# A change to a kernel

A Trainium2 kernel in raw Bass. Each change is traced through the code before it is run; then its result is given, and at the end why.

## The inputs

From the reference program:

~~~python
kernel_name = 'mk_lm_tower_d2_tok_ids1024_r4_f1807c'
~~~

The reference program's inputs, by name, type and shape:

~~~text
x: int32 [2, 1024]
L0_tok_emb: float32 [8000, 256]
L0_tok_Wq: float32 [256, 256]
L0_tok_bq: float32 [256]
L0_tok_Wk: float32 [256, 256]
L0_tok_bk: float32 [256]
L0_tok_Wv: float32 [256, 256]
L0_tok_bv: float32 [256]
L0_tok_Wo: float32 [256, 256]
L0_tok_bo: float32 [256]
L0_attn_Wq: float32 [256, 256]
L0_attn_bq: float32 [256]
L0_attn_Wk: float32 [256, 256]
L0_attn_bk: float32 [256]
L0_attn_Wv: float32 [256, 256]
L0_attn_bv: float32 [256]
L0_attn_Wo: float32 [256, 256]
L0_attn_bo: float32 [256]
L0_attn_Wqs: float32 [3, 16]
L0_attn_bqs: float32 [3]
L0_attn_Wks: float32 [3, 16]
L0_attn_bks: float32 [3]
L0_attn_Wvs: float32 [3, 16]
L0_attn_bvs: float32 [3]
L0_attn_temp: float32 []
L0_ffn_clip_x: float32 [1]
L0_ffn_clip_down: float32 [1]
L0_ffn_w_gate: float32 [704, 256]
L0_ffn_w_up: float32 [704, 256]
L0_ffn_w_down: float32 [256, 704]
L1_attn_norm_weight: float32 [256]
L1_attn_router_w: float32 [8, 256]
L1_attn_router_b: float32 [8]
L1_attn_w_hg: float32 [8, 512, 256]
L1_attn_w_out: float32 [8, 256, 256]
L1_ffn_Wqkv: float32 [6, 256, 3072]
L1_ffn_q_scale: float32 [6, 64]
L1_ffn_k_scale: float32 [6, 64]
L1_ffn_Wo: float32 [6, 1024, 256]
L1_ffn_ln_g: float32 [6, 256]
L1_ffn_ln_b: float32 [6, 256]
L1_ffn_W1: float32 [6, 256, 1364]
L1_ffn_b1: float32 [6, 1364]
L1_ffn_W2: float32 [6, 682, 256]
L1_ffn_b2: float32 [6, 256]
~~~

## The kernel

This version passes the check below. Parts that the changes do not touch are left out, as marked.

~~~python
from contextlib import ExitStack
import numpy as np
import concourse.bass as bass
from concourse import mybir
P = 128
D = 256
BATCH = 2
SEQ = 1024
TOK = BATCH * SEQ
TILES = TOK // P
QT = SEQ // P
DC = D // P
CH = 512
CHUNKS = TOK // CH
HEADS = 16
HD = D // HEADS
VOCAB = 8000
ITERS = BATCH * HEADS
VW = 32
# ... lines 20 to 27 left out
class Core:
    def __init__(self, nc, ctx, ins, out):
        self.nc, self.ctx, self.ins, self.out = nc, ctx, ins, out
        self.n = 0
    def sem(self, name):
        self.n += 1
        return self.nc.alloc_semaphore(name=f"{name}_{self.n}")
    def sb(self, ctx, name, shape, dt=F32):
        self.n += 1
        return ctx.enter_context(self.nc.sbuf_tensor(f"{name}_{self.n}", shape, dt))
def wait(eng, sem, value):
    if isinstance(value, int) and value <= 0:
# ... lines 40 to 46 stand in the diff
    qs, ks = at
    for blk in range(4):
# ... lines 49 to 55 stand in the diff
        idf = c.sb(ctx, "idf", [P, 2, TILES])
        row = c.sb(ctx, "row", [P, TILES], I32)
        XT = c.sb(ctx, "XT", [P, 2, DC, CH])
        wq = c.sb(ctx, "wq", [P, 2, DC, D])
        wv = c.sb(ctx, "wv", [P, DC, D])
        bqk = c.sb(ctx, "bqk", [P, 2, DC])
# ... lines 62 to 78 stand in the diff
                with nc.allow_non_contiguous_dma(reason="token ids, 8 KB once, and bias columns"):
                    sp.dma_start(ids[:, :], ins["x"].rearrange("b (t p) -> p (b t)", p=P)).then_inc(ids_loaded, 16)
                    sp.dma_start(c.ident[:, :], ins["identity"]).then_inc(ident_loaded, 16)
                    for i, name in enumerate(("q", "k")):
                        sp.dma_start(wq[:, i, :, :], ins[f"L0_tok_W{name}_T"].rearrange("(k p) n -> p k n", p=P)).then_inc(qk_loaded, 16)
                        sp.dma_start(bqk[:, i, :], ins[f"L0_tok_b{name}"].rearrange("(k p) -> p k", p=P)).then_inc(qk_loaded, 16)
                    sp.dma_start(wv[:, :, :], ins["L0_tok_Wv_T"].rearrange("(k p) n -> p k n", p=P)).then_inc(v_loaded, 16)
# ... lines 86 to 108 stand in the diff
                for t in range(TILES):
                    pool.indirect_dma_start(
                        out=c.X[:, t, :], out_offset=None, in_=ins["L0_tok_emb"],
                        in_offset=bass.IndirectOffsetOnAxis(ap=row[:, t:t + 1], axis=0)).then_inc(gathered[t // PAIR], 16)
            @block.tensor
            def _(pe):
                def turn(g):
# ... lines 116 to 119 left out
                    for i in range(PAIR):
                        for k in range(DC):
                            mm = pe.transpose(c.PS[:, g % 2, (PAIR * k + i) * P:(PAIR * k + i + 1) * P],
                                              c.X[:, PAIR * g + i, k * P:(k + 1) * P], c.ident[:, :])
                    mm.then_inc(turned, 1)
                def query_key(n):
                    ch, which, m = units[n]
# ... lines 127 to 129 left out
                    wait(pe, qk_high, n - 1)
                    for k in range(DC):
                        mm = pe.matmul(c.PS[:, 4 + n % 2, :], wq[:, which, k, m * P:(m + 1) * P], XT[:, ch % 2, k, :],
                                       start=(k == 0), stop=(k == DC - 1))
                    mm.then_inc(qk_done, 1)
# ... lines 135 to 147 left out
                for ch in range(CHUNKS):
                    for u in range(4):
                        query_key(4 * ch + u)
                        if u in (0, 2) and ch + 1 < CHUNKS:
# ... lines 152 to 155 left out
            def _(act):
                act.wait_ge(ident_loaded, 16)
                nothing = c.ident[:, :].rearrange("p (o f) -> p o f", o=1).to_broadcast([P, RING * SEQ // P, P])
                act.activation(qs[:, :, :].rearrange("p r (a f) -> p (r a) f", f=P), nothing, ACT.Copy, scale=0.0).then_inc(cleared, 1)
                act.activation(ks[:, :, :].rearrange("p r (a f) -> p (r a) f", f=P), nothing, ACT.Copy, scale=0.0).then_inc(cleared, 1)
                act.wait_ge(scaled, 1)
                for n, (ch, which, m) in enumerate(units):
                    bias = bqs[:, m:m + 1] if which == 0 else bqk[:, 1, m:m + 1]
# ... lines 164 to 172 stand in the diff
                dve.tensor_copy(idf[:, 0, :], ids[:, :]).then_inc(id_step, 1)
                dve.wait_ge(id_step, 1)
                dve.tensor_scalar(idf[:, 1, :], idf[:, 0, :], 0.0, float(VOCAB), ALU.is_lt, ALU.mult).then_inc(id_step, 1)
# ... lines 176 to 179 left out
                def take(g):
                    dve.wait_ge(turned, g + 1)
                    if g >= 4:
                        dve.wait_ge(qk_done, 4 * (g // 2 - 1))
                        dve.wait_ge(v_done, 2 * (g // 2 - 1))
                    at = (g % 2) * PAIR * P
                    dve.tensor_copy(XT[:, (g // 2) % 2, :, at:at + PAIR * P],
                                    c.PS[:, g % 2, :].rearrange("p (k t) -> p k t", k=DC)).then_inc(taken, 1)
# ... lines 188 to 194 stand in the diff
                    dve.tensor_tensor(V[:, b * HEADS:(b + 1) * HEADS, q:q + PAIR, 0:HD].rearrange("p h q d -> p q h d"),
                                      c.PS[:, 6 + g % 2, :].rearrange("p (q h d) -> p q h d", q=PAIR, h=HEADS),
                                      bv[:, :, :].rearrange("p (o h) d -> p o h d", o=1).to_broadcast([P, PAIR, HEADS, HD]), ALU.add).then_inc(v_out, 1)
                dve.memset(V[:, :, :, HD:HD + 1], 1.0)
                dve.memset(V[:, :, :, HD + 1:VW], 0.0)
# ... lines 200 to 206 left out
                for ch in range(CHUNKS):
                    for u in range(4):
                        if u in (1, 3) and ch + 1 < CHUNKS:
                            take(2 * ch + 2 + u // 2)
                        split(4 * ch + u)
                        if u in (1, 3):
                            add_bias(2 * ch + u // 2)
# ... lines 214 to 219 stand in the diff
def load_spin_weights(c, sp, s):
    ins, pre, loaded = c.ins, "L0_attn", s["loaded"]
    for i, name in enumerate(("q", "k")):
        sp.dma_start(s["wq"][:, i, :, :], ins[f"{pre}_W{name}_T"].rearrange("(k p) n -> p k n", p=P)).then_inc(loaded, 16)
        sp.dma_start(s["bqk"][:, i, :], ins[f"{pre}_b{name}"].rearrange("(k p) -> p k", p=P)).then_inc(loaded, 16)
    sp.dma_start(s["wv"][:, :, :], ins[f"{pre}_Wv_T"].rearrange("(k p) n -> p k n", p=P)).then_inc(loaded, 16)
    sp.dma_start(s["bv"][:, :, :], ins[f"{pre}_bv"].rearrange("(o h d) -> o h d", o=1, h=HEADS).to_broadcast([P, HEADS, HD])).then_inc(loaded, 16)
    sp.dma_start(s["factor"][:, :], ins[f"{pre}_temp"].rearrange("(o d) -> o d", o=1).to_broadcast([P, 1])).then_inc(loaded, 16)
    sp.dma_start(s["stacks"][:, :, :, :], ins["spin_w"].rearrange("s (k p) n -> p s k n", p=P)).then_inc(loaded, 16)
    sp.dma_start(s["sbias"][:, :], ins["spin_b"]).then_inc(loaded, 16)
    sp.dma_start(s["bqk"][:, 2, :], ins[f"{pre}_bv"].rearrange("(k p) -> p k", p=P)).then_inc(loaded, 16)
# ... lines 231 to 237 stand in the diff
        CT = c.sb(ctx, "CT", [P, 2, DC, PAIR * P])
        XT = c.sb(ctx, "XT", [P, 2, DC, CH])
        stats = c.sb(ctx, "stats", [P, TILES, 6])
        moments = c.sb(ctx, "moments", [P, TILES, 2])
        shifted = c.sb(ctx, "shifted", [P, TILES])
# ... lines 243 to 270 stand in the diff
            @block.sync
            def _(sp):
# ... lines 273 to 304 stand in the diff
                pool.wait_ge(power_set, 1)
                for ch in range(CHUNKS):
# ... lines 307 to 312 left out
            def _(pe):
                def turn(kind, g):
                    at = turns.index((kind, g))
                    if at >= 2:
                        before, g2 = turns[at - 2]
                        pe.wait_ge(c_taken if before == "c" else x_taken, g2 + 1)
                    if kind == "x":
                        pe.wait_ge(normed, PAIR * g + PAIR)
                    for i in range(PAIR):
                        t = PAIR * g + i
                        for k in range(DC):
                            src = c.X[:, t, k * P:(k + 1) * P] if kind == "x" else context[:, t % QT, t // QT * D + k * P:t // QT * D + (k + 1) * P]
                            mm = pe.transpose(c.PS[:, at % 2, (PAIR * k + i) * P:(PAIR * k + i + 1) * P], src, c.ident[:, :])
                    mm.then_inc(c_turned if kind == "c" else x_turned, 1)
# ... lines 327 to 334 left out
                def query_key(n):
                    ch, which, m = units[n]
                    pe.wait_ge(x_taken, 2 * ch + 2)
                    wait(pe, qk_high, n - 1)
                    for k in range(DC):
                        mm = pe.matmul(c.PS[:, 4 + n % 2, :], s["wq"][:, which, k, m * P:(m + 1) * P], XT[:, ch % 2, k, :],
                                       start=(k == 0), stop=(k == DC - 1))
                    mm.then_inc(qk_done, 1)
# ... lines 343 to 360 left out
                    mm.then_inc(fold_done, 1)
                def spin(ch, i):
# ... lines 363 to 384 stand in the diff
                    out_projection(2 * ch)
                    out_projection(2 * ch + 1)
                out_chunk(0)
                out_chunk(1)
                pe.wait_ge(s["loaded"], 16 * SPIN_LOADS)
# ... lines 390 to 406 left out
            def _(act):
# ... lines 408 to 411 left out
                def take_x(g):
                    act.wait_ge(x_turned, g + 1)
                    if g >= 4:
                        ch = g // 2 - 2
                        act.wait_ge(qk_done, 4 * ch + 4)
# ... lines 417 to 419 left out
                    act.activation(XT[:, (g // 2) % 2, :, at:at + PAIR * P],
                                   c.PS[:, turn_bank("x", g), :].rearrange("p (k t) -> p k t", k=DC), ACT.Copy).then_inc(x_taken, 1)
                def take_query_key(n):
                    ch, which, m = units[n]
                    bias = bqs[:, m:m + 1] if which == 0 else s["bqk"][:, 1, m:m + 1]
# ... lines 425 to 443 stand in the diff
                take_x(1)
                take_context(4)
# ... lines 446 to 461 left out
            def _(dve):
                def add_output(g):
                    dve.wait_ge(projected, g + 1)
                    dve.tensor_tensor(c.H[:, PAIR * g:PAIR * g + PAIR, :], c.PS[:, 2, :].rearrange("p (t d) -> p t d", t=PAIR),
                                      w["bo"][:, :].rearrange("p (o d) -> p o d", o=1).to_broadcast([P, PAIR, D]), ALU.add).then_inc(added, 1)
                def count(ch):
                    for t in range(4 * ch, 4 * ch + 4):
                        dve.wait_ge(added, t // PAIR + 1)
                        dve.bn_stats(stats[:, t, :], c.H[:, t, :]).then_inc(counted, 1)
# ... lines 471 to 473 left out
                def norm(ch):
                    dve.wait_ge(rstd_ready, ch + 1)
                    for t in range(4 * ch, 4 * ch + 4):
                        dve.tensor_scalar(c.X[:, t, :], c.H[:, t, :], moments[:, t, 0:1], rstd[:, t:t + 1],
                                          ALU.subtract, ALU.mult).then_inc(normed, 1)
# ... lines 479 to 485 stand in the diff
                    dve.tensor_tensor(V[:, b * HEADS:(b + 1) * HEADS, q:q + PAIR, 0:HD].rearrange("p h q d -> p q h d"),
# ... lines 487 to 515 stand in the diff
                    count(ch)
                out_chunk(0)
                dve.wait_ge(s["loaded"], 16 * SPIN_LOADS)
# ... lines 519 to 530 left out
                norm(2)
                out_chunk(3)
                project_chunk(1)
# ... lines 534 to 539 stand in the diff
        V = c.sb(outer, "V", [P, ITERS, QT, VW])
        qs = c.sb(outer, "q_stack", [P, RING, SEQ], F32R)
        ks = c.sb(outer, "k_stack", [P, RING, SEQ], F32R)
        context = c.sb(outer, "context", [P, QT, ITERS * HD])
# ... lines 544 to 546 left out
        spin = outer.enter_context(ExitStack())
        s["wq"], s["wv"] = c.sb(spin, "spin_wq", [P, 2, DC, D]), c.sb(spin, "spin_wv", [P, DC, D])
        s["bqk"], s["bv"] = c.sb(spin, "spin_bqk", [P, 3, DC]), c.sb(spin, "spin_bv", [P, HEADS, HD])
        s["raw"] = c.sb(spin, "spin_raw", [P, 3, DC, D])
# ... lines 551 to 570 stand in the diff
    return m
def attend(c, V, qs, ks, scratch, loaded, context, rows, beside):
    nc = c.nc
    HALVES = SEQ // CH
    UNITS = HALVES * QT
    QUARTERS = 4
# ... lines 577 to 579 left out
    ctx = ExitStack()
    vh = c.sb(ctx, "v_head", [P, RING, QT, VW])
# ... lines 582 to 593 left out
    row_loaded = [c.sem(f"row_loaded{r}") for r in range(RING)]
# ... lines 595 to 609 left out
    def over_heads(eng, step, last, others):
        for t in range(RING):
# ... lines 612 to 614 left out
        with eng.Fori(1, ITERS // RING) as turn:
            for u in range(RING):
                step(turn * RING + u, u, turn)
        for t in range(ITERS // RING * RING, ITERS + last):
            if t in others:
                others[t](eng)
            step(t, t % RING, t // RING)
    def stage(t, u, turn, lag):
        if isinstance(t, int) and not 0 <= t - lag < ITERS:
            return None
        return t - lag, (u - lag) % RING, (turn if u >= lag else turn - 1)
    with nc.Block() as block:
        @block.sync
        def _(sp):
            def load(h):
                it, r, turn = h
                wait(sp, st_done, UNITS * (it - RING) + UNITS)
                stack_loads(c, sp, (qs, ks), scratch, it, r, rows, loaded)
            def place_row(h):
                it, r, turn = h
                sp.wait_ge(row_taken, it + 1)
                sp.dma_start(qs[P - 1:P, r, :].rearrange("o (a t) -> o a t", a=QT).bitcast(F32),
# ... lines 637 to 645 left out
        def _(pool):
            def take_values(h):
                it, r, turn = h
                wait(pool, pv_done, 2 * (it - RING) + 2)
                pool.tensor_copy(vh[:, r, :, :], V[:, bass.ds(it, 1), :, :].rearrange("p o q v -> p (o q) v")).then_inc(v_taken, 1)
# ... lines 651 to 656 left out
        def _(pe):
            def score_for_max(h, k):
                it, r, turn = h
                q, half = k // 2, k % 2
                if k == 0:
                    pe.wait_ge(loaded[r], 128 * turn + 128)
# ... lines 663 to 768 left out
        def _(act):
            def take_row(h):
                it, r, turn = h
                act.wait_ge(row_done, it + 1)
                if not isinstance(it, int) or it >= 2:
                    act.wait_ge(row_loaded[(r - 2) % RING], 16 * (turn if r >= 2 else turn - 1) + 16)
# ... lines 775 to 780 left out
            def exponential(h, k):
# ... lines 782 to 785 left out
                act.activation(probs[:, k // 2, (k % 2) * CH:(k % 2 + 1) * CH], ST(r, k), ACT.Exp).then_inc(exp_done, 1)
# ... lines 787 to 813 left out
        def _(dve):
            def maximum(h, k):
# ... lines 816 to 819 left out
                dve.tensor_reduce(maxima[:, k // 2, k % 2:k % 2 + 1], SM(r, k), AX.X, ALU.max).then_inc(sm_maxed, 1)
            def row_maxima(h):
# ... lines 822 to 824 left out
                dve.tensor_reduce(neg_max[:, r % 2, :], maxima[:, :, :], AX.X, ALU.max, negate=True).then_inc(max_ready, 1)
            def invert(h):
# ... lines 827 to 830 left out
                dve.reciprocal(recip[:, :].rearrange("p (c g o) -> p c g o", c=2, g=QUARTERS), view[:, :, :, HD:HD + 1]).then_inc(ctx_recip, 1)
            def finish(h):
# ... lines 833 to 836 left out
                by = recip[:, :].rearrange("p (c g o) -> p c g o", c=2, g=QUARTERS).to_broadcast([P, 2, QUARTERS, HD])
                dve.tensor_tensor(out, view[:, :, :, 0:HD], by, ALU.mult).then_inc(ctx_done, 1)
# ... lines 839 to 875 left out
IC = (INNER0 + P - 1) // P
# ... lines 877 to 882 left out
class QuantisedWeights:
    def __init__(self, c, ctx, shared):
# ... lines 885 to 899 left out
        self.cleared, self.loaded, self.biased = c.sem("ffn_cleared"), c.sem("ffn_loaded"), c.sem("h_biased")
# ... lines 901 to 903 left out
    def load(self, c, sp):
        full = IC - 1
        sp.wait_ge(self.cleared, 1)
        for w, name in enumerate(("L0_ffn_w_gate", "L0_ffn_w_up")):
            sp.dma_start(self.wide[:, w, 0:full, :], c.ins[name][0:full * P, :].rearrange("(j p) d -> p j d", p=P)).then_inc(self.loaded, 16)
            sp.dma_start(self.wide[0:INNER0 - full * P, w, full, :], c.ins[name][full * P:INNER0, :]).then_inc(self.loaded, 16)
        sp.dma_start(self.down[:, :, :], c.ins["L0_ffn_w_down"].rearrange("(m p) n -> p m n", p=P)).then_inc(self.loaded, 16)
        with c.nc.allow_non_contiguous_dma(reason="two clip factors"):
            for i, name in enumerate(("L0_ffn_clip_x", "L0_ffn_clip_down")):
                sp.dma_start(self.clips[:, i, 0:1], c.ins[name].rearrange("(o d) -> o d", o=1).to_broadcast([P, 1])).then_inc(self.loaded, 16)
# ... lines 914 to 917 left out
    def exponent(self, c, act):
        act.wait_ge(self.loaded, 16 * 7)
        act.activation(self.clips[:, :, 1], self.clips[:, :, 0], ACT.Exp, scale=-1.0).then_inc(self.clip_exp, 1)
    def round(self, c, dve):
        up, dsc, inv, clips = self.up_scale, self.dsc, self.inv, self.clips
        link = chained(dve, self.step)
        dve.wait_ge(self.loaded, 16 * 7)
        dve.tensor_reduce(up[:, :, :], self.wide[:, :, :, :], AX.X, ALU.max, apply_absolute_value=True).then_inc(self.step, 1)
        dve.tensor_reduce(dsc[:, 0, :], self.down[:, :, :], AX.X, ALU.max, apply_absolute_value=True).then_inc(self.step, 1)
# ... lines 927 to 942 left out
def join_outputs(c, context, wo, m):
    nc = c.nc
    gate_banks = [(w, j0, k) for w in range(2) for k in range(DC) for j0 in range(0, IC, 4)]
    with ExitStack() as ctx:
# ... lines 947 to 963 left out
        with nc.Block() as block:
# ... lines 965 to 1031 left out
            def _(act):
# ... lines 1033 to 1036 left out
                def take_gate(n):
# ... lines 1038 to 1040 left out
                    act.activation(m.gateT[:, w, k, at:end], c.PS[:, 4 + n % 2, 0:CH // 2].bitcast(BF16)[:, 0:end - at], ACT.Copy).then_inc(w_taken, 1)
# ... lines 1042 to 1053 left out
                for w in range(2):
                    act.activation(wq[:, w, :, :], m.wide[:, w, :, :], ACT.Copy, bias=-MAGIC).then_inc(w_rounded, 1)
                    take_context(2 + w)
                act.activation(dq[:, :, :], m.down[:, :, :], ACT.Copy, bias=-MAGIC).then_inc(w_rounded, 1)
# ... lines 1058 to 1070 left out
            def _(dve):
                def add_output(g):
                    dve.wait_ge(projected, g + 1)
                    at = slice(PAIR * g, PAIR * g + PAIR)
                    dve.tensor_tensor(c.H[:, at, :], c.PS[:, 2 + g % 2, :].rearrange("p (t d) -> p t d", t=PAIR), c.H[:, at, :], ALU.add).then_inc(added, 1)
                def count(ch):
                    for t in range(4 * ch, 4 * ch + 4):
                        dve.wait_ge(added, t // PAIR + 1)
                        dve.bn_stats(stats[:, t, :], c.H[:, t, :]).then_inc(counted, 1)
# ... lines 1080 to 1115 left out
def feed_forward(c, m, x):
    nc, ins = c.nc, c.ins
    E = EXPERTS
    with ExitStack() as ctx:
# ... lines 1120 to 1146 left out
        x_clipped, x_magic, x_rounded, x_turned, x_taken = c.sem("x_clipped"), c.sem("x_magic"), c.sem("x_rounded"), c.sem("x_turned"), c.sem("x_taken")
# ... lines 1148 to 1153 left out
        units = [(ch, j) for ch in range(CHUNKS) for j in range(IC)]
# ... lines 1155 to 1435 left out
def recurrence(c, x, spilled):
    nc = c.nc
    E = EXPERTS
    with ExitStack() as ctx:
# ... lines 1440 to 1453 left out
        mixed_in, multiplied, summed = c.sem("mixed_in"), c.sem("multiplied"), c.sem("summed")
# ... lines 1455 to 1458 left out
        units = [(b, k) for b in range(BATCH) for k in range(DC)]
# ... lines 1460 to 1462 left out
        with nc.Block() as block:
# ... lines 1464 to 1565 left out
            def _(dve):
                def mix(n):
                    b, o = units[n]
                    dst = x.mixed[:, b, :, :].rearrange("p k (w i) -> p k w i", w=2)[:, :, :, o * P:(o + 1) * P]
                    for e in range(E):
                        if n == 0:
                            dve.wait_ge(x.hg_loaded[e], 16)
                        src = x.whg[:, e, :, :].rearrange("p k (w i) -> p k w i", w=2)[:, :, :, o * P:(o + 1) * P]
# ... lines 1574 to 1616 left out
LIN = LH * LD
# ... lines 1618 to 1624 left out
GATE_AT = 64
def local_layers(c, spilled):
    nc, ins = c.nc, c.ins
    with ExitStack() as ctx:
        Y = c.X
        H = c.sb(ctx, "H_back", [P, TILES, D])
        V = c.sb(ctx, "V", [P, 2, LIN])
# ... lines 1632 to 1745 left out
        with nc.Block() as block:
            @block.sync
            def _(sp):
# ... lines 1749 to 1839 left out
                first = (0, 0, 0)
# ... lines 1841 to 1977 left out
            def _(pe):
# ... lines 1979 to 2017 left out
                def scores(tile, u):
                    n, j, ly = tile
                    first = j % QT == 0
# ... lines 2021 to 2162 left out
            def _(act):
# ... lines 2164 to 2177 left out
                def take_qk(tile, w, half):
# ... lines 2179 to 2184 left out
                    src = wide("qk"[w], half, j)
# ... lines 2186 to 2200 left out
                def take_k(tile, half):
# ... lines 2202 to 2204 left out
                    src = turned("kt", half, j).rearrange("p (i t) -> p i t", i=4)
# ... lines 2206 to 2224 left out
                def exponentials(tile, q):
# ... lines 2226 to 2228 left out
                    for i in range(4):
                        h = 4 * q + i
                        src = probs[:, h, :]
                        ins_ = act.activation(probs[:, h, :], src, ACT.Exp, bias=neg[:, h:h + 1], accum_out=psum_[:, h:h + 1])
                    ins_.then_inc(exp_done[q], 1)
                def gelu(tile, part):
# ... lines 2235 to 2242 left out
                    else:
                        act.activation(hg[:, 4, :], bank[:, 0:P], ACT.Gelu, bias=b1[:, W2C + 4:W2C + 5])
                        ins_ = act.activation(hg[0:TAIL1, 5, :], bank[GATE_AT:GATE_AT + TAIL1, 2 * P:3 * P], ACT.Gelu,
                                              bias=b1[GATE_AT:GATE_AT + TAIL1, W2C + 5:W2C + 6])
# ... lines 2247 to 2291 left out
            def _(dve):
# ... lines 2293 to 2338 left out
                def maxima(tile, q):
# ... lines 2340 to 2342 left out
                    src = probs[:, 4 * q:4 * q + 4, :]
# ... lines 2344 to 2480 left out
def program(nc, ins, out):
    with ExitStack() as ctx:
        c = Core(nc, ctx, ins, out)
        c.PS = ctx.enter_context(nc.psum_tensor("PS", [P, 8, CH], F32))
        c.ident = c.sb(ctx, "ident", [P, P])
        c.identb = c.sb(ctx, "identb", [P, P], BF16)
        c.X = c.sb(ctx, "X", [P, TILES, D])
        spilled = nc.dram_tensor("spilled", (P, TILES, D), F32, kind="Internal").ap()
        with ExitStack() as first:
            c.H = c.sb(first, "H", [P, TILES, D])
            shared = c.sb(first, "shared", [P, 6 * CH])
# ... lines 2492 to 2499 left out
def rotary_tables():
    half = np.arange(0, LD, 2, dtype=np.float32)
# ... lines 2502 to 2507 left out
    scale = base[None, :].astype(np.float64) ** power[:, None].astype(np.float64)
    scale = np.concatenate([scale, scale], -1)
# ... lines 2510 to 2512 left out
def layouts(inputs):
# ... lines 2514 to 2522 left out
    spin_w, spin_b = np.zeros((5, HEADS, HD, 3, 32), np.float32), np.zeros((3, 32, 5), np.float32)
    for s, (w, order) in enumerate((("q", (0, 1, 2)), ("k", (1, 2, 0)), ("k", (2, 0, 1)), ("v", (1, 2, 0)), ("v", (2, 0, 1)))):
        for comp, source in enumerate(order):
# ... lines 2526 to 2540 left out
    qs, ks = a["L1_ffn_q_scale"], a["L1_ffn_k_scale"]
# ... lines 2542 to 2559 left out
def kernel(**inputs):
# ... lines 2561 to 2564 left out
    ins = {k: nc.dram_tensor(f"in_{k}", v.shape, mybir.dt.from_np(v.dtype), kind="ExternalInput").ap()
# ... lines 2566 to 2570 left out
~~~

## The check

Each version is built for the chip and then run in the instruction-level simulator with its race detector on. The run must end, and the outputs must be finite and agree with the reference within bounds. A version can fail by a data race, a semaphore race, a deadlock, NaN or inf, wrong values, a read of memory that it has not written, or a refusal by the build. The simulator fills memory that was never written with NaN and refuses most reads of bytes that still belong to an earlier tile.

## Change 1, to the kernel above

~~~diff
--- before.py
+++ after.py
@@ -40,7 +40,8 @@
         return
     eng.wait_ge(sem, value)
 RING = 6
-EARLY = 5
+OUT_RING = 4
+EARLY = 2
 HPC = P // HD
 PAIR = 2
 def stack_loads(c, eng, at, scratch, it, r, rows, loaded):
@@ -49,7 +50,7 @@
         for dst, part in ((qs, blk // 2), (ks, 2 + blk % 2)):
             eng.dma_start(dst[32 * blk:32 * blk + rows, r, :].bitcast(F32),
                           scratch[part, bass.ds(it, 1), 0:rows, :].rearrange("o r s -> (o r) s")).then_inc(loaded[r], 16)
-def token_projections(c, V, qs, ks, scratch, loaded, w, spin_w):
+def token_projections(c, V, qs, ks, scratch, loaded, w, spin_w, stored):
     nc, ins = c.nc, c.ins
     with ExitStack() as ctx:
         ids = c.sb(ctx, "ids", [P, TILES], I32)
@@ -62,17 +63,16 @@
         bqs = c.sb(ctx, "bqs", [P, DC])
         bv = c.sb(ctx, "bv", [P, HEADS, HD])
         whole = c.sb(ctx, "whole", [P, 2, CH])
-        high = c.sb(ctx, "high", [P, 2, CH], F32R)
-        low = c.sb(ctx, "low", [P, 2, CH], F32R)
+        high, low = (c.H[:, 8 * i:8 * i + 8, :].rearrange("p t d -> p (t d)").rearrange("p (n t) -> p n t", n=OUT_RING).bitcast(F32R) for i in range(2))
         ids_loaded, ident_loaded, id_step = c.sem("ids_loaded"), c.sem("ident_loaded"), c.sem("id_step")
         qk_loaded, v_loaded, wo_loaded = c.sem("qk_loaded"), c.sem("v_loaded"), c.sem("wo_loaded")
         gathered = [c.sem(f"gathered{g}") for g in range(TILES // PAIR)]
         cleared, scaled, ident_ready = c.sem("cleared"), c.sem("scaled"), c.sem("identb_ready")
         turned, taken = c.sem("x_turned"), c.sem("x_taken")
         qk_done, qk_whole, qk_high, qk_low = c.sem("qk_done"), c.sem("qk_whole"), c.sem("qk_high"), c.sem("qk_low")
-        stored = [c.sem("stored0"), c.sem("stored1")]
         v_done, v_out = c.sem("v_done"), c.sem("v_out")
         units = [(ch, which, m) for ch in range(CHUNKS) for which in range(2) for m in range(DC)]
+        late = []
         with nc.Block() as block:
             @block.sync
             def _(sp):
@@ -86,23 +86,25 @@
                     sp.dma_start(bv[:, :, :], ins["L0_tok_bv"].rearrange("(o h d) -> o h d", o=1, h=HEADS).to_broadcast([P, HEADS, HD])).then_inc(v_loaded, 16)
                     load_output_weights(c, sp, "L0_tok", w, wo_loaded)
                     load_spin_weights(c, sp, spin_w)
-                for n, (ch, which, m) in enumerate(units):
+                def store(sp, n):
+                    ch, which, m = units[n]
                     b, off = ch // 2, (ch % 2) * CH
                     it0 = b * HEADS + m * HPC
                     for half, (src, ready) in enumerate(((high, qk_high), (low, qk_low))):
                         sp.wait_ge(ready, n + 1)
                         sp.dma_start(scratch[2 * which + half, it0:it0 + HPC, 0:HD, off:off + CH],
-                                     src[:, n % 2, :].bitcast(F32)).then_inc(stored[n % 2], 16)
-                    r = n - (len(units) - 1 - EARLY)
-                    if 0 <= r < EARLY:
+                                     src[:, n % OUT_RING, :].bitcast(F32)).then_inc(stored[n % OUT_RING], 16)
+                for n in range(len(units) - 1):
+                    store(sp, n)
+                    r = {9: 0, 11: 1}.get(n)
+                    if r is not None:
                         if r == 0:
                             sp.wait_ge(cleared, 3)
-                            for u in range(2):
-                                sp.wait_ge(stored[u], 32 * len(units) // 4)
+                            for u in range(OUT_RING):
+                                sp.wait_ge(stored[u], 16 * len(units) // OUT_RING)
                         stack_loads(c, sp, (qs, ks), scratch, r, r, HD, loaded)
-                for u in range(2):
-                    sp.wait_ge(stored[u], 32 * len(units) // 2)
                 sp.wait_ge(wo_loaded, 32)
+                late.append(lambda sp: store(sp, len(units) - 1))
             @block.gpsimd
             def _(pool):
                 pool.wait_ge(id_step, 4)
@@ -164,9 +166,9 @@
                     by = 0.25 if which == 0 else 1.0
                     act.wait_ge(qk_done, n + 1)
                     wait(act, qk_low, n - 1)
-                    wait(act, stored[n % 2], 32 * (n // 2))
+                    wait(act, stored[n % OUT_RING], 32 * (n // OUT_RING))
                     act.activation(whole[:, n % 2, :], c.PS[:, 4 + n % 2, :], ACT.Identity, bias=bias, scale=by).then_inc(qk_whole, 1)
-                    act.activation(high[:, n % 2, :], c.PS[:, 4 + n % 2, :], ACT.Identity, bias=bias, scale=by).then_inc(qk_high, 1)
+                    act.activation(high[:, n % OUT_RING, :], c.PS[:, 4 + n % 2, :], ACT.Identity, bias=bias, scale=by).then_inc(qk_high, 1)
             @block.vector
             def _(dve):
                 dve.wait_ge(ids_loaded, 16)
@@ -188,7 +190,7 @@
                 def split(n):
                     dve.wait_ge(qk_whole, n + 1)
                     dve.wait_ge(qk_high, n + 1)
-                    dve.tensor_tensor(low[:, n % 2, :], whole[:, n % 2, :], high[:, n % 2, :].bitcast(F32), ALU.subtract).then_inc(qk_low, 1)
+                    dve.tensor_tensor(low[:, n % OUT_RING, :], whole[:, n % 2, :], high[:, n % OUT_RING, :].bitcast(F32), ALU.subtract).then_inc(qk_low, 1)
                 def add_bias(g):
                     b, q = PAIR * g // QT, PAIR * g % QT
                     dve.wait_ge(v_done, g + 1)
@@ -214,6 +216,12 @@
                     if ch == 0:
                         dve.wait_ge(cleared, 2)
                         dve.memset(ks[96:P, :, :].bitcast(F32), 1.0).then_inc(cleared, 1)
+        def last_store(sp):
+            for store in late:
+                store(sp)
+            for u in range(OUT_RING):
+                sp.wait_ge(stored[u], 32 * len(units) // OUT_RING)
+        return last_store
 def load_output_weights(c, sp, pre, w, loaded):
     sp.dma_start(w["wo"][:, :, :], c.ins[f"{pre}_Wo_T"].rearrange("(k p) n -> p k n", p=P)).then_inc(loaded, 16)
     sp.dma_start(w["bo"][:, :], c.ins[f"{pre}_bo"].rearrange("(o d) -> o d", o=1).to_broadcast([P, D])).then_inc(loaded, 16)
@@ -231,7 +239,8 @@
     for i, name in enumerate(("q", "k", "v")):
         sp.dma_start(s["raw"][:, i, :, :], ins[f"{pre}_W{name}"].rearrange("(k p) n -> p k n", p=P)).then_inc(loaded, 16)
 SPIN_LOADS = 13
-def spin_projections(c, V, qs, ks, scratch, loaded, context, w, s, shared):
+SPIN_RING = 3
+def spin_projections(c, V, qs, ks, scratch, loaded, context, w, s, shared, after):
     nc, ins = c.nc, c.ins
     spins = 5
     with ExitStack() as ctx:
@@ -243,28 +252,30 @@
         power = c.sb(ctx, "power", [P, TILES])
         rstd = c.sb(ctx, "rstd", [P, TILES])
         bqs = c.sb(ctx, "bqs", [P, DC])
-        whole, high, low = (shared[:, 2 * CH * i:2 * CH * (i + 1)].rearrange("p (n t) -> p n t", n=2) for i in range(3))
-        high, low = high.bitcast(F32R), low.bitcast(F32R)
+        whole = c.sb(ctx, "whole", [P, 2, CH])
+        high, low = (shared[:, SPIN_RING * CH * i:SPIN_RING * CH * (i + 1)].rearrange("p (n t) -> p n t", n=SPIN_RING).bitcast(F32R) for i in range(2))
         folded = c.sb(ctx, "folded", [P, spins, DC, 96])
         fold_bias = c.sb(ctx, "fold_bias", [96, spins])
         five = c.sb(ctx, "five", [96, spins, CH])
-        products = c.sb(ctx, "products", [96, 2, CH])
-        cross = c.sb(ctx, "cross", [96, CH])
         s_high = c.sb(ctx, "s_high", [96, 2, CH], F32R)
         s_low = c.sb(ctx, "s_low", [96, 2, CH], F32R)
+        last_high, last_low = (c.X[0:96, 4 * i:4 * i + 4, :].rearrange("p t d -> p (t d)").rearrange("p (n t) -> p n t", n=2).bitcast(F32R) for i in range(2))
         power_set, scaled, wo_loaded, empty_stored = c.sem("power_set"), c.sem("scaled"), c.sem("wo_loaded"), c.sem("empty_stored")
         c_turned, c_taken, projected, added = c.sem("c_turned"), c.sem("c_taken"), c.sem("projected"), c.sem("added")
         counted, moments_ready, shift_done, rstd_ready, normed = c.sem("counted"), c.sem("moments_ready"), c.sem("shift_done"), c.sem("rstd_ready"), c.sem("normed")
         x_turned, x_taken = c.sem("x_turned"), c.sem("x_taken")
-        qk_done, qk_whole, qk_high, qk_low = c.sem("qk_done"), c.sem("qk_whole"), c.sem("qk_high"), c.sem("qk_low")
-        stored = [c.sem("stored0"), c.sem("stored1")]
+        qk_done, qk_whole = c.sem("qk_done"), c.sem("qk_whole")
+        qk_high, qk_low, spin_split, spin_stored, stored = (after[n] for n in ("qk_high", "qk_low", "spin_split", "spin_stored", "stored"))
+        late = []
         v_done, v_out, fold_done, fold_out = c.sem("v_done"), c.sem("v_out"), c.sem("fold_done"), c.sem("fold_out")
         spin_done, spin_out, multiplied, crossed = c.sem("spin_done"), c.sem("spin_out"), c.sem("multiplied"), c.sem("crossed")
-        spin_high, spin_split, spin_stored = c.sem("spin_high"), c.sem("spin_split"), c.sem("spin_stored")
+        spin_high = c.sem("spin_high")
         units = [(ch, which, m) for ch in range(CHUNKS) for which in range(2) for m in range(DC)]
         origin = (0, 1, 1, 2, 2)
         turns = [("c", 0), ("c", 1), ("c", 2), ("c", 3), ("x", 0), ("x", 1), ("c", 4), ("c", 5),
                  ("x", 2), ("x", 3), ("c", 6), ("c", 7), ("x", 4), ("x", 5), ("x", 6), ("x", 7)]
+        def spin_parts(ch):
+            return (s_high, s_low) if ch + 1 < CHUNKS else (last_high, last_low)
         def turn_bank(kind, g):
             return turns.index((kind, g)) % 2
         with nc.Block() as block:
@@ -273,32 +284,39 @@
                 load_output_weights(c, sp, "L0_attn", w["next"], wo_loaded)
                 for part in range(4):
                     sp.dma_start(scratch[part, :, HD + 3, :].rearrange("(p a) s -> p a s", a=2), qs[HD:2 * HD, 0:2, :].bitcast(F32)).then_inc(empty_stored, 16)
-                for n, (ch, which, m) in enumerate(units):
+                def store(sp, n):
+                    ch, which, m = units[n]
                     b, off = ch // 2, (ch % 2) * CH
                     it0 = b * HEADS + m * HPC
                     for half, (src, ready) in enumerate(((high, qk_high), (low, qk_low))):
                         sp.wait_ge(ready, n + 1)
                         sp.dma_start(scratch[2 * which + half, it0:it0 + HPC, 0:HD, off:off + CH],
-                                     src[:, n % 2, :].bitcast(F32)).then_inc(stored[n % 2], 16)
-                    if n % 4 == 3:
-                        for which2 in range(2):
-                            sp.wait_ge(spin_split, 2 * ch + which2 + 1)
-                            for half, src in enumerate((s_high, s_low)):
-                                for comp in range(3):
-                                    sp.dma_start(scratch[2 * which2 + half, b * HEADS:(b + 1) * HEADS, HD + comp, off:off + CH],
-                                                 src[32 * comp:32 * comp + HEADS, which2, :].bitcast(F32)).then_inc(spin_stored, 16)
-                    r = n - (len(units) - 1 - EARLY)
-                    if 0 <= r < EARLY:
-                        if r == 0:
-                            sp.wait_ge(empty_stored, 64)
-                            sp.wait_ge(spin_stored, 16 * 12 * CHUNKS // 2)
-                            for u in range(2):
-                                sp.wait_ge(stored[u], 32 * len(units) // 4)
-                        stack_loads(c, sp, (qs, ks), scratch, r, r, HD + 4, loaded)
-                for u in range(2):
-                    sp.wait_ge(stored[u], 32 * len(units) // 2)
-                sp.wait_ge(spin_stored, 16 * 12 * CHUNKS)
+                                     src[:, n % SPIN_RING, :].bitcast(F32)).then_inc(stored[n % SPIN_RING], 16)
+                def store_spins(sp, ch, which):
+                    b, off = ch // 2, (ch % 2) * CH
+                    sp.wait_ge(spin_split, 2 * ch + which + 1)
+                    for half, src in enumerate(spin_parts(ch)):
+                        for comp in range(3):
+                            sp.dma_start(scratch[2 * which + half, b * HEADS:(b + 1) * HEADS, HD + comp, off:off + CH],
+                                         src[32 * comp:32 * comp + HEADS, which, :].bitcast(F32)).then_inc(spin_stored, 16)
+                for ch in range(CHUNKS):
+                    store(sp, 4 * ch)
+                    store_spins(sp, ch, 0)
+                    store(sp, 4 * ch + 1)
+                    store(sp, 4 * ch + 2)
+                    if ch == 2:
+                        sp.wait_ge(empty_stored, 64)
+                        sp.wait_ge(spin_stored, 16 * 12 * CHUNKS // 2)
+                        for u in range(SPIN_RING):
+                            sp.wait_ge(stored[u], 32 * len([n for n in range(len(units) // 2) if n % SPIN_RING == u]))
+                    if ch >= 2:
+                        stack_loads(c, sp, (qs, ks), scratch, ch - 2, ch - 2, HD + 4, loaded)
+                    if ch + 1 < CHUNKS:
+                        store_spins(sp, ch, 1)
+                        store(sp, 4 * ch + 3)
                 sp.wait_ge(wo_loaded, 32)
+                late.append(lambda sp: store_spins(sp, CHUNKS - 1, 1))
+                late.append(lambda sp: store(sp, len(units) - 1))
             @block.gpsimd
             def _(pool):
                 pool.memset(power[:, :], -0.5).then_inc(power_set, 1)
@@ -363,22 +381,24 @@
                     n = spins * ch + i
                     if n < 2:
                         pe.wait_ge(fold_out, 2 * spins)
+                    if i == 0:
+                        pe.wait_ge(x_taken, 2 * ch + 2)
                     wait(pe, spin_out, n - 1)
                     for k in range(DC):
                         mm = pe.matmul(c.PS[0:96, 6 + n % 2, :], folded[:, i, k, :], XT[:, ch % 2, k, :], start=(k == 0), stop=(k == DC - 1))
                     mm.then_inc(spin_done, 1)
                 def project_chunk(ch):
+                    spin(ch, 0)
                     query_key(4 * ch)
-                    spin(ch, 0)
+                    spin(ch, 1)
                     query_key(4 * ch + 1)
-                    spin(ch, 1)
+                    spin(ch, 2)
                     values(2 * ch)
+                    spin(ch, 3)
                     query_key(4 * ch + 2)
-                    spin(ch, 2)
+                    spin(ch, 4)
                     query_key(4 * ch + 3)
-                    spin(ch, 3)
                     values(2 * ch + 1)
-                    spin(ch, 4)
                 def out_chunk(ch):
                     turn("c", 2 * ch)
                     turn("c", 2 * ch + 1)
@@ -425,19 +445,24 @@
                     by = s["factor"][:, 0:1] if which == 0 else 1.0
                     act.wait_ge(qk_done, n + 1)
                     wait(act, qk_low, n - 1)
-                    wait(act, stored[n % 2], 32 * (n // 2))
+                    wait(act, stored[n % SPIN_RING], 32 * (n // SPIN_RING))
                     act.activation(whole[:, n % 2, :], c.PS[:, 4 + n % 2, :], ACT.Identity, bias=bias, scale=by).then_inc(qk_whole, 1)
-                    act.activation(high[:, n % 2, :], c.PS[:, 4 + n % 2, :], ACT.Identity, bias=bias, scale=by).then_inc(qk_high, 1)
+                    act.activation(high[:, n % SPIN_RING, :], c.PS[:, 4 + n % 2, :], ACT.Identity, bias=bias, scale=by).then_inc(qk_high, 1)
                 def take_spin(ch, i):
                     act.wait_ge(spin_done, spins * ch + i + 1)
-                    wait(act, spin_split, 2 * ch)
+                    wait(act, spin_split, 2 * ch if i else 2 * ch - 1)
                     act.activation(five[:, i, :], c.PS[0:96, 6 + (spins * ch + i) % 2, :], ACT.Identity,
                                    bias=fold_bias[:, i:i + 1], scale=s["factor"][0:96, 0:1] if i == 0 else 1.0).then_inc(spin_out, 1)
                 def project_chunk(ch):
-                    for i in range(4):
-                        take_query_key(4 * ch + i)
-                        take_spin(ch, i)
+                    take_spin(ch, 0)
+                    take_query_key(4 * ch)
+                    take_spin(ch, 1)
+                    take_query_key(4 * ch + 1)
+                    take_spin(ch, 2)
+                    take_spin(ch, 3)
+                    take_query_key(4 * ch + 2)
                     take_spin(ch, 4)
+                    take_query_key(4 * ch + 3)
                 for g in range(4):
                     take_context(g)
                 take_x(0)
@@ -479,7 +504,7 @@
                 def split(n):
                     dve.wait_ge(qk_whole, n + 1)
                     dve.wait_ge(qk_high, n + 1)
-                    dve.tensor_tensor(low[:, n % 2, :], whole[:, n % 2, :], high[:, n % 2, :].bitcast(F32), ALU.subtract).then_inc(qk_low, 1)
+                    dve.tensor_tensor(low[:, n % SPIN_RING, :], whole[:, n % 2, :], high[:, n % SPIN_RING, :].bitcast(F32), ALU.subtract).then_inc(qk_low, 1)
                 def add_bias(g):
                     b, q = PAIR * g // QT, PAIR * g % QT
                     dve.wait_ge(v_done, g + 1)
@@ -487,29 +512,33 @@
                                       c.PS[:, 3, :].rearrange("p (q h d) -> p q h d", q=PAIR, h=HEADS),
                                       s["bv"][:, :, :].rearrange("p (o h) d -> p o h d", o=1).to_broadcast([P, PAIR, HEADS, HD]), ALU.add).then_inc(v_out, 1)
                 def split_spins(ch, which, src):
-                    wait(dve, spin_stored, 16 * 12 * ch)
-                    dve.tensor_copy(s_high[:, which, :], src).then_inc(spin_high, 1)
+                    to_high, to_low = spin_parts(ch)
+                    if ch + 1 < CHUNKS:
+                        wait(dve, spin_stored, 16 * 12 * ch)
+                    else:
+                        dve.wait_ge(x_turned, 4)
+                    dve.tensor_copy(to_high[:, which, :], src).then_inc(spin_high, 1)
                     dve.wait_ge(spin_high, 2 * ch + which + 1)
-                    dve.tensor_tensor(s_low[:, which, :], src, s_high[:, which, :].bitcast(F32), ALU.subtract).then_inc(spin_split, 1)
+                    dve.tensor_tensor(to_low[:, which, :], src, to_high[:, which, :].bitcast(F32), ALU.subtract).then_inc(spin_split, 1)
                 def cross_products(ch):
                     dve.wait_ge(spin_out, spins * ch + 4)
-                    dve.tensor_tensor(products[:, 1, :], five[:, 2, :], five[:, 3, :], ALU.mult).then_inc(multiplied, 1)
+                    dve.tensor_tensor(five[:, 2, :], five[:, 2, :], five[:, 3, :], ALU.mult).then_inc(multiplied, 1)
                     dve.wait_ge(spin_out, spins * ch + 5)
-                    dve.tensor_tensor(products[:, 0, :], five[:, 1, :], five[:, 4, :], ALU.mult).then_inc(multiplied, 1)
+                    dve.tensor_tensor(five[:, 1, :], five[:, 1, :], five[:, 4, :], ALU.mult).then_inc(multiplied, 1)
                     dve.wait_ge(multiplied, 2 * ch + 2)
-                    dve.tensor_tensor(cross[:, :], products[:, 0, :], products[:, 1, :], ALU.subtract).then_inc(crossed, 1)
+                    dve.tensor_tensor(five[:, 1, :], five[:, 1, :], five[:, 2, :], ALU.subtract).then_inc(crossed, 1)
                     dve.wait_ge(crossed, ch + 1)
                 def project_chunk(ch):
-                    split(4 * ch)
                     dve.wait_ge(spin_out, spins * ch + 1)
                     split_spins(ch, 0, five[:, 0, :])
+                    split(4 * ch)
                     split(4 * ch + 1)
                     add_bias(2 * ch)
                     split(4 * ch + 2)
+                    cross_products(ch)
+                    split_spins(ch, 1, five[:, 1, :])
                     split(4 * ch + 3)
                     add_bias(2 * ch + 1)
-                    cross_products(ch)
-                    split_spins(ch, 1, cross[:, :])
                 def out_chunk(ch):
                     add_output(2 * ch)
                     add_output(2 * ch + 1)
@@ -534,6 +563,13 @@
                 norm(3)
                 project_chunk(2)
                 project_chunk(3)
+        def last_stores(sp):
+            for store in late:
+                store(sp)
+            for u in range(SPIN_RING):
+                sp.wait_ge(stored[u], 32 * len([n for n in range(len(units)) if n % SPIN_RING == u]))
+            sp.wait_ge(spin_stored, 16 * 12 * CHUNKS)
+        return last_stores
 def attentions(c, shared):
     nc = c.nc
     with ExitStack() as outer:
@@ -551,20 +587,23 @@
         s["stacks"], s["sbias"], s["factor"] = c.sb(spin, "spin_w", [P, 5, DC, 96]), c.sb(spin, "spin_b", [96, 5]), c.sb(spin, "factor", [P, 1])
         s["loaded"] = c.sem("spin_loaded")
         spin_loaded = [c.sem(f"spin_stack_loaded{r}") for r in range(RING)]
+        after = {n: c.sem(n) for n in ("qk_high", "qk_low", "spin_split", "spin_stored")}
+        after["stored"] = [c.sem(f"qk_stored{u}") for u in range(SPIN_RING)]
         first = nc.dram_tensor("tok_qk", (4, ITERS, HD, SEQ), F32, kind="Internal").ap()
         second = nc.dram_tensor("spin_qk", (4, ITERS, HD + 4, SEQ), F32, kind="Internal").ap()
         with nc.cleanup_on_exit():
             loaded = [c.sem(f"stack_loaded{r}") for r in range(RING)]
-            token_projections(c, V, qs, ks, first, loaded, w, s)
-            attend(c, V, qs, ks, first, loaded, context, HD, {})
-            spin_projections(c, V, qs, ks, second, spin_loaded, context, w, s, shared)
+            first_stored = [c.sem(f"stored{u}") for u in range(OUT_RING)]
+            last_store = token_projections(c, V, qs, ks, first, loaded, w, s, first_stored)
+            attend(c, V, qs, ks, first, loaded, context, HD, {"sp": {0: last_store}})
+            last_stores = spin_projections(c, V, qs, ks, second, spin_loaded, context, w, s, shared, after)
         spin.close()
         with nc.cleanup_on_exit():
             with ExitStack() as weights:
                 m = QuantisedWeights(c, weights, shared)
                 attend(c, V, qs, ks, second, spin_loaded, context, HD + 4, {
                     "pool": {0: lambda pool: m.clear(c, pool), RING - 1: lambda pool: m.add_bias(c, pool, w["next"]["bo"])},
-                    "sp": {RING - 1: lambda sp: m.load(c, sp)},
+                    "sp": {0: last_stores, RING - 1: lambda sp: m.load(c, sp)},
                     "act": {ITERS + 1: lambda act: m.exponent(c, act)},
                     "dve": {ITERS + 2: lambda dve: m.round(c, dve)}})
                 join_outputs(c, context, w["next"]["wo"], m)
~~~

### Trace

1. Hunks in order:
- `EARLY` 5→2, new `OUT_RING = 4`.
- Token projections: `high`/`low` move to `c.H` tiles 0-7 and 8-15 as rings of 4; `stored` becomes 4 passed semaphores; early stack loads at n=9 and 11; unit 15's store and the final waits go to `last_store`.
- Token ACT and DVE index by `OUT_RING`.
- Spin projections: `whole` gets its own 4 KiB; `high`/`low` become rings of 3 in `shared`; `products` and `cross` are gone; `last_high`/`last_low` lie in `c.X`; five semaphore groups come from `after`.
- Spin SP order is rewritten, and its final `stored` and `spin_stored` waits move to `last_stores`.
- PE, ACT and DVE chunk orders change; `cross_products` works in place in `five`.
- `attentions` runs the late stores at SP step 0 of each `attend`.

2. Do the token views fit? `c.H[:, 8*i:8*i+8, :]` is 8·256 = 2048 floats, or 4 slots of 512. The F32R bitcast keeps 4-byte elements. H's printed writer after this is the spin `add_output`, in the block after the first `attend`. `last_store` waits for all four semaphores at 128 (4 units × 32) inside that `attend`. The source bytes outlive the DMAs.

3. Can the token ring waits be met early? ACT at n=0-3 waits for nothing, at n=4 for `stored[0]` ≥ 32, and at n=15 for `stored[3]` ≥ 96. Each counts every earlier unit of its slot, and none later can have been issued. At n=9 SP waits for 64 on each semaphore, with units 8 and 9 already issued. ACT had waited for `stored[0]` ≥ 64 before `high` of 8 and for `stored[1]` ≥ 64 before `high` of 9, so units 0, 4, 1 and 5 were complete. Slots 2 and 3 hold only two units. Heads 0 and 1 belong to batch 0, which is units 0-7. The threshold is sound.

4. Does `EARLY = 2` break `attend`? The lines that choose which head is loaded are left out. The early loads are now `r` = 0 and 1. Any other batch-0 head reads scratch already complete by step 3, and `last_store` sits at step 0, before batch-1 loads can be reached. The printed lines show no fault here.

5. Spin ring waits: at ch=2 the thresholds for units 0-7 are 96, 96 and 64. Units 8, 9 and 10 have been issued. ACT waits `32 * (n // 3)` before them, which is 64 on slot 2, 96 on slot 0 and 96 on slot 1. No later increment substitutes. `spin_stored` ≥ 384 comes after store (2,0), but DVE waited for 384 before producing that part. This closes too.

6. Deadlock in the new chunk order? ACT runs spin0, qk0, spin1, qk1, spin2, spin3, qk2, spin4, qk3. PE runs spin0, qk0, spin1, qk1, spin2, values, spin3, qk2, spin4, qk3, values. qk2 on ACT needs `qk_low` ≥ 4ch+1, given by `split(4*ch)`, which of this chunk's work needs only spin0 and qk0. `cross_products` needs spin4, which PE issues before qk3. `values(2*ch+1)` needs bank 3 emptied by `add_bias(2*ch)`, before the cross product on DVE. For unit 6, ACT needs unit 3 stored; SP issues that after `store_spins(0, 1)`, which depends on chunk 0 only. No cycle.

7. `five` reuse: `take_spin(ch, 0)` waits for `spin_split` ≥ 2ch-1, which is the split that reads `five[0]`. For i ≥ 1 the wait is 2ch, after the split that reads `five[1]`. In place, `five[2]` and `five[1]` are products, and `multiplied` ≥ 2ch+2 orders the subtraction. `crossed` orders its reader.

8. `last_high`/`last_low`: X tiles 0-3 and 4-7, partitions 0-95, 1024 floats each as 2×512. `x_turned` ≥ 4 means PE has read tiles 0-7, and PE's turns waited for `normed`. The late DMA reads persistent memory. Sound.

9. Are `s_high`/`s_low` safe after the function returns? They are released with `ctx`. Chunk 2's twelve stores read them, and no wait on `spin_stored` above 384 remains in the block. The complete wait, 768, is on SP in `attend`. Adding up shown tensors puts them about 48 KiB above the freed base, plausibly under `probs`. A first `probs` write probably needs a row that SP places after `last_stores`. The allocations and PE waits are left out, so this place stays open.

10. What about `shared`? `high` is floats 0-1535 and `low` is 1536-3071; slot 2 is 1024-1535 and 2560-3071. Unit 14 uses slot 2 and unit 13 slot 1. SP issues both in the block and waits only for `wo_loaded`. Unit 15 (slot 0) is issued in `attend`. The removed `for u in range(2): sp.wait_ge(stored[u], ...)` used to finish all of these before the function ended. A DMA's issue gives no completion: the Trainium skill's DMA page says only the full semaphore count shows that the transfer is done.

11. Who touches `shared` next? `QuantisedWeights(c, weights, shared)` takes it. `m.load` waits for `self.cleared` before writing `wide`, so `m.clear` appears to write padding of `wide`. `wide` is indexed `[:, w, j, :]` with 2·IC·256 floats; IC=6 would give 3072 = 6·CH, exactly the size of `shared`. The constructor lines are left out, but the size match and the passed argument point to `wide` lying there. The padded slab j=5 would then be floats 1280-1535 and 2816-3071, inside slot 2 of `high` and `low`.

12. Is the clear ordered after unit 14's stores? `"pool": {0: lambda pool: m.clear(c, pool), ...}` runs at Pool's step 0. `"sp": {0: last_stores, ...}` runs at SP's step 0. They are different instruction streams, and no printed wait on `after["stored"]` stands on Pool. `m.load` is safe, because SP itself waited. The clear is not: unit 14's DMA reads all 128 partitions of slot 2, so any partitions cleared there overlap it.

13. Weighing: rings, order and in-place arithmetic hold. The moved completion waits protect SP's later work and what waits for it, while Pool's step-0 clear of memory behind `shared` is ordered by nothing shown. The second, weaker exposure is `s_high`/`s_low`. Both would be reported as unordered accesses. The forecast is a data race at the start of the second `attend`, with remaining doubt about the hidden placement of `wide`.

Verdict before the run: it fails with a data race (chance of passing: 36 in 100).

### Result

The version passed the check. It also gave the right result on a Trainium2 chip.

## Why change 1 passed

A near version failed with a semaphore race:

~~~text
SemaphoreRace: Pool (I-5444) clears semaphore 193:spin_stored_146 from 672 to 0 but is not ordered after these increments of it, which may then land after it:
  SP (I-4576) (incremented it to 400)
  SP (I-4577) (incremented it to 416)
  SP (I-4578) (incremented it to 432)
  SP (I-4579) (incremented it to 448)
  SP (I-4580) (incremented it to 464)
  SP (I-4581) (incremented it to 480)
  SP (I-4604) (incremented it to 496)
  SP (I-4605) (incremented it to 512)
~~~

From that version to this one:

~~~diff
--- before.py
+++ after.py
@@ -241,5 +241,5 @@
 SPIN_LOADS = 13
 SPIN_RING = 3
-def spin_projections(c, V, qs, ks, scratch, loaded, context, w, s, shared, stored):
+def spin_projections(c, V, qs, ks, scratch, loaded, context, w, s, shared, after):
     nc, ins = c.nc, c.ins
     spins = 5
@@ -265,9 +265,10 @@
         counted, moments_ready, shift_done, rstd_ready, normed = c.sem("counted"), c.sem("moments_ready"), c.sem("shift_done"), c.sem("rstd_ready"), c.sem("normed")
         x_turned, x_taken = c.sem("x_turned"), c.sem("x_taken")
-        qk_done, qk_whole, qk_high, qk_low = c.sem("qk_done"), c.sem("qk_whole"), c.sem("qk_high"), c.sem("qk_low")
+        qk_done, qk_whole = c.sem("qk_done"), c.sem("qk_whole")
+        qk_high, qk_low, spin_split, spin_stored, stored = (after[n] for n in ("qk_high", "qk_low", "spin_split", "spin_stored", "stored"))
         late = []
         v_done, v_out, fold_done, fold_out = c.sem("v_done"), c.sem("v_out"), c.sem("fold_done"), c.sem("fold_out")
         spin_done, spin_out, multiplied, crossed = c.sem("spin_done"), c.sem("spin_out"), c.sem("multiplied"), c.sem("crossed")
-        spin_high, spin_split, spin_stored = c.sem("spin_high"), c.sem("spin_split"), c.sem("spin_stored")
+        spin_high = c.sem("spin_high")
         units = [(ch, which, m) for ch in range(CHUNKS) for which in range(2) for m in range(DC)]
         origin = (0, 1, 1, 2, 2)
@@ -587,5 +588,6 @@
         s["loaded"] = c.sem("spin_loaded")
         spin_loaded = [c.sem(f"spin_stack_loaded{r}") for r in range(RING)]
-        second_stored = [c.sem(f"spin_stored{u}") for u in range(SPIN_RING)]
+        after = {n: c.sem(n) for n in ("qk_high", "qk_low", "spin_split", "spin_stored")}
+        after["stored"] = [c.sem(f"qk_stored{u}") for u in range(SPIN_RING)]
         first = nc.dram_tensor("tok_qk", (4, ITERS, HD, SEQ), F32, kind="Internal").ap()
         second = nc.dram_tensor("spin_qk", (4, ITERS, HD + 4, SEQ), F32, kind="Internal").ap()
@@ -595,5 +597,5 @@
             last_store = token_projections(c, V, qs, ks, first, loaded, w, s, first_stored)
             attend(c, V, qs, ks, first, loaded, context, HD, {"sp": {0: last_store}})
-            last_stores = spin_projections(c, V, qs, ks, second, spin_loaded, context, w, s, shared, second_stored)
+            last_stores = spin_projections(c, V, qs, ks, second, spin_loaded, context, w, s, shared, after)
         spin.close()
         with nc.cleanup_on_exit():
~~~

The place most likely to break is semaphore lifetime. `last_stores` carries the final waits, with chunk 3's second spin store and unit 15's store, past the first `with nc.cleanup_on_exit():` into the second `attend`.

In the near version `spin_stored` came from `c.sem("spin_stored")` inside that scope. The message shows Pool clearing it from 672 to 0. The count fits: seven of the eight spin-store groups are issued in the block, 7·6·16 = 672. SP had waited only for `16 * 12 * CHUNKS // 2` = 384, and the first unordered increment listed is the one to 400. The wait for 768 came after the clear.

This version creates `after = {n: c.sem(n) for n in ("qk_high", "qk_low", "spin_split", "spin_stored")}` and `after["stored"]` before that `with`. The cleanup that raised the message therefore leaves them alone, and the final waits come in the second scope. The late stores' waits on `qk_high`, `qk_low` and `spin_split` also keep their counts; resetting only those is not run. `first_stored` may stay inside, because its `last_store` runs in the first `attend`, in the same scope.

The rule, that a semaphore's earlier increments must be ordered before its clear, comes from the message; that the scope of creation decides the clear is read from the code difference.

The trace in hindsight. Steps 11 and 12 went wrong, and step 13 built its forecast on them; step 10 is right that unit 14's stores are issued in the block without a completion wait there. Step 11 assumed `IC=6` and that `wide` lies in `shared`, from a size match. Step 12 then assumed that `m.clear` writes slot 2 while unit 14's DMA reads it. No printed line fixes that address or what is cleared, so the fault should have stayed an open question; the passing run reported no such race. Which line orders or separates these accesses is not printed.

The place no step visited is `with nc.cleanup_on_exit():`. Step 1 listed the five semaphore groups taken from `after`, yet no step asked why they are created outside the scope while `first_stored` is created inside. Comparing both with the position of `last_stores` would have shown the deliberate protection and the real risk.

Step 9's second exposure, `s_high`/`s_low`, was likewise left open and then counted in step 13; the run reported no race there either. The ring thresholds of steps 3 and 5 recount correctly.

To carry over. When a DMA or its final wait is moved past a cleanup scope, check that every semaphore it increments or waits on is created outside that scope, and that its last increment is waited for before any clear.
